# Deeper buffering of the attention weights between the softmax split, the DMA transpose and the attend matmuls

A Trainium2 kernel in raw Bass, reviewed for correctness before it was run.

## The reference

~~~python
import numpy as np
import jax
import jax.numpy as jnp
def _softmax(x, axis=-1):
    return jax.nn.softmax(x, axis=axis)
def _gelu(x):
    return jax.nn.gelu(x, approximate=True)
def _silu(x):
    return jax.nn.silu(x)
def _sigmoid(x):
    return jax.nn.sigmoid(x)
def _layernorm(x, axis=-1, eps=1e-05):
    m = jnp.mean(x, axis=axis, keepdims=True)
    v = jnp.var(x, axis=axis, keepdims=True)
    return (x - m) / jnp.sqrt(v + eps)
def _scatter_add(tgt, idx, src, axis=0):
    return tgt.at[idx].add(src)
def _segment_sum(src, seg, n):
    return jax.ops.segment_sum(src, seg, n)
kernel_name = 'mk_adj_resnorm_d2_adj_r2_614392'
def setup_inputs(seed: int=0):
    np.random.seed(seed)
    _w = jnp.asarray
    def _rec_inputs():
        import jax
        import jax.numpy as jnp
        _gk = jax.random.key(seed)
        x = -0.0001538 + 1 * jax.random.normal(jax.random.fold_in(_gk, 1), (32, 256, 384), jnp.float32)
        _w = (1.0 + jnp.arange(256, dtype=jnp.float32)) ** (-0.5)
        _w = _w / _w.mean()
        _pij = jnp.clip(0.0625 * _w[:, None] * _w[None, :], 0.0, 1.0)
        _a = jax.random.uniform(jax.random.fold_in(_gk, 2), (32, 256, 256)) < _pij
        _af = _a.astype(jnp.float32)
        adj = _af
        return (x, adj)
    x, adj = _rec_inputs()
    def _L0_gnn_setup():
        import jax, jax.numpy as jnp
        import numpy as np
        LN_EPS = 1e-12
        def _digcn_forward(hidden_state, adjacency_matrix, Wl, bl, Ws, bs, Wr, br, ln_w, ln_b):
            B, S, D = hidden_state.shape
            temper = jnp.asarray(D, jnp.float32) ** 0.5
            i = jnp.arange(S)
            upper = (i[None, :] > i[:, None]).astype(hidden_state.dtype)
            lower = (i[None, :] < i[:, None]).astype(hidden_state.dtype)
            def layer(h, params):
                wl, b_l, ws, b_s, wr, b_r, g, beta = params
                u = jnp.einsum('bid,bjd->bij', h, h) / temper
                a = jax.nn.softmax(u, axis=-1)
                delta = a * adjacency_matrix
                attn = delta / (jnp.sum(delta, axis=-1, keepdims=True) + 1e-10)
                hl = h @ wl.T + b_l
                hs = h @ ws.T + b_s
                hr = h @ wr.T + b_r
                diag_a = jnp.diagonal(attn, axis1=1, axis2=2)
                ctx = jnp.einsum('bij,bjd->bid', attn * upper, hl) + diag_a[..., None] * hs + jnp.einsum('bij,bjd->bid', attn * lower, hr)
                mean = ctx.mean(-1, keepdims=True)
                var = ctx.var(-1, keepdims=True)
                o = (ctx - mean) / jnp.sqrt(var + LN_EPS) * g + beta
                return (jax.nn.relu(o), None)
            out, _ = jax.lax.scan(layer, hidden_state, (Wl, bl, Ws, bs, Wr, br, ln_w, ln_b))
            return out
        key = jax.random.key(seed)
        ks = jax.random.split(key, 6)
        B, S, D, L = (8, 512, 384, 2)
        scale = (1.0 / D) ** 0.5
        hidden_state = jax.random.normal(ks[0], (B, S, D), jnp.float32)
        adjacency_matrix = (jax.random.uniform(ks[1], (B, S, S)) < 0.05).astype(jnp.float32)
        Wl = jax.random.normal(ks[2], (L, D, D), jnp.float32) * scale
        Ws = jax.random.normal(ks[3], (L, D, D), jnp.float32) * scale
        Wr = jax.random.normal(ks[4], (L, D, D), jnp.float32) * scale
        bl = jnp.zeros((L, D), jnp.float32)
        bs = jnp.zeros((L, D), jnp.float32)
        br = jnp.zeros((L, D), jnp.float32)
        ln_w = jnp.ones((L, D), jnp.float32)
        ln_b = jnp.zeros((L, D), jnp.float32)
        return dict(hidden_state=hidden_state, adjacency_matrix=adjacency_matrix, Wl=Wl, bl=bl, Ws=Ws, bs=bs, Wr=Wr, br=br, ln_w=ln_w, ln_b=ln_b)
    _L0_gnn_all = _L0_gnn_setup()
    _L0_gnn_in = {k: v for k, v in _L0_gnn_all.items() if k in ('Wl', 'bl', 'Ws', 'bs', 'Wr', 'br', 'ln_w', 'ln_b')}
    del _L0_gnn_all
    def _L1_gnn_setup():
        import jax, jax.numpy as jnp
        import numpy as np
        B, N, D, H = (8, 512, 384, 12)
        HD = D // H
        def _split_heads(x):
            b, n, _ = x.shape
            return x.reshape(b, n, H, HD).transpose(0, 2, 1, 3)
        key = jax.random.key(seed)
        ks = jax.random.split(key, 10)
        input_graph = jax.random.normal(ks[0], (B, N, D), dtype=jnp.float32)
        u = jax.random.uniform(ks[1], (B, N, N), dtype=jnp.float32)
        keep = jax.random.uniform(ks[2], (B, N, N)) < 0.15
        adj = jnp.where(keep, u, 0.0)
        s = 1.0 / np.sqrt(D)
        Wq = jax.random.normal(ks[3], (D, D), dtype=jnp.float32) * s
        bq = jnp.zeros((D,), dtype=jnp.float32)
        Wk = jax.random.normal(ks[4], (D, D), dtype=jnp.float32) * s
        bk = jnp.zeros((D,), dtype=jnp.float32)
        Wv = jax.random.normal(ks[5], (D, D), dtype=jnp.float32) * s
        bv = jnp.zeros((D,), dtype=jnp.float32)
        beta = jnp.asarray(0.1, dtype=jnp.float32)
        return {'input_graph': input_graph, 'adj': adj, 'Wq': Wq, 'bq': bq, 'Wk': Wk, 'bk': bk, 'Wv': Wv, 'bv': bv, 'beta': beta}
    _L1_gnn_all = _L1_gnn_setup()
    _L1_gnn_in = {k: v for k, v in _L1_gnn_all.items() if k in ('Wq', 'bq', 'Wk', 'bk', 'Wv', 'bv', 'beta')}
    del _L1_gnn_all
    return {'x': x, 'adj': adj, 'L0_gnn_Wl': _L0_gnn_in['Wl'], 'L0_gnn_bl': _L0_gnn_in['bl'], 'L0_gnn_Ws': _L0_gnn_in['Ws'], 'L0_gnn_bs': _L0_gnn_in['bs'], 'L0_gnn_Wr': _L0_gnn_in['Wr'], 'L0_gnn_br': _L0_gnn_in['br'], 'L0_gnn_ln_w': _L0_gnn_in['ln_w'], 'L0_gnn_ln_b': _L0_gnn_in['ln_b'], 'L1_gnn_Wq': _L1_gnn_in['Wq'], 'L1_gnn_bq': _L1_gnn_in['bq'], 'L1_gnn_Wk': _L1_gnn_in['Wk'], 'L1_gnn_bk': _L1_gnn_in['bk'], 'L1_gnn_Wv': _L1_gnn_in['Wv'], 'L1_gnn_bv': _L1_gnn_in['bv'], 'L1_gnn_beta': _L1_gnn_in['beta']}
def reference(x, adj, L0_gnn_Wl, L0_gnn_bl, L0_gnn_Ws, L0_gnn_bs, L0_gnn_Wr, L0_gnn_br, L0_gnn_ln_w, L0_gnn_ln_b, L1_gnn_Wq, L1_gnn_bq, L1_gnn_Wk, L1_gnn_bk, L1_gnn_Wv, L1_gnn_bv, L1_gnn_beta):
    import jax
    import jax.numpy as jnp
    def _L0_gnn_ref(hidden_state, adjacency_matrix, Wl, bl, Ws, bs, Wr, br, ln_w, ln_b):
        import jax, jax.numpy as jnp
        import numpy as np
        LN_EPS = 1e-12
        def _digcn_forward(hidden_state, adjacency_matrix, Wl, bl, Ws, bs, Wr, br, ln_w, ln_b):
            B, S, D = hidden_state.shape
            temper = jnp.asarray(D, jnp.float32) ** 0.5
            i = jnp.arange(S)
            upper = (i[None, :] > i[:, None]).astype(hidden_state.dtype)
            lower = (i[None, :] < i[:, None]).astype(hidden_state.dtype)
            def layer(h, params):
                wl, b_l, ws, b_s, wr, b_r, g, beta = params
                u = jnp.einsum('bid,bjd->bij', h, h) / temper
                a = jax.nn.softmax(u, axis=-1)
                delta = a * adjacency_matrix
                attn = delta / (jnp.sum(delta, axis=-1, keepdims=True) + 1e-10)
                hl = h @ wl.T + b_l
                hs = h @ ws.T + b_s
                hr = h @ wr.T + b_r
                diag_a = jnp.diagonal(attn, axis1=1, axis2=2)
                ctx = jnp.einsum('bij,bjd->bid', attn * upper, hl) + diag_a[..., None] * hs + jnp.einsum('bij,bjd->bid', attn * lower, hr)
                mean = ctx.mean(-1, keepdims=True)
                var = ctx.var(-1, keepdims=True)
                o = (ctx - mean) / jnp.sqrt(var + LN_EPS) * g + beta
                return (jax.nn.relu(o), None)
            out, _ = jax.lax.scan(layer, hidden_state, (Wl, bl, Ws, bs, Wr, br, ln_w, ln_b))
            return out
        return _digcn_forward(hidden_state, adjacency_matrix, Wl, bl, Ws, bs, Wr, br, ln_w, ln_b)
    def _L1_gnn_ref(input_graph, adj, Wq, bq, Wk, bk, Wv, bv, beta):
        import jax, jax.numpy as jnp
        import numpy as np
        B, N, D, H = (8, 512, 384, 12)
        HD = D // H
        def _split_heads(x):
            b, n, _ = x.shape
            return x.reshape(b, n, H, HD).transpose(0, 2, 1, 3)
        q = _split_heads(input_graph @ Wq + bq)
        k = _split_heads(input_graph @ Wk + bk)
        v = _split_heads(input_graph @ Wv + bv)
        scores = jnp.einsum('bhqd,bhkd->bhqk', q, k) / jnp.sqrt(jnp.asarray(HD, input_graph.dtype))
        adj_e = adj[:, None, :, :]
        scores = scores + beta * adj_e
        scores = jnp.where(adj_e > 0, scores, jnp.asarray(-9000000000000000.0, scores.dtype))
        probs = jax.nn.softmax(scores, axis=-1)
        out = jnp.einsum('bhqk,bhkd->bhqd', probs, v)
        return out.transpose(0, 2, 1, 3).reshape(input_graph.shape[0], input_graph.shape[1], D)
    x = _layernorm(x + _L0_gnn_ref(x, adj, L0_gnn_Wl, L0_gnn_bl, L0_gnn_Ws, L0_gnn_bs, L0_gnn_Wr, L0_gnn_br, L0_gnn_ln_w, L0_gnn_ln_b), axis=-1)
    x = _layernorm(x + _L1_gnn_ref(x, adj, L1_gnn_Wq, L1_gnn_bq, L1_gnn_Wk, L1_gnn_bk, L1_gnn_Wv, L1_gnn_bv, L1_gnn_beta), axis=-1)
    return x
_drawn_inputs = setup_inputs
def setup_inputs(seed=0):
    import zlib
    import numpy as np
    out = dict(_drawn_inputs(seed))
    spreads = {'L0_gnn_bl': (0.0, 0.1),
     'L0_gnn_bs': (0.0, 0.1),
     'L0_gnn_br': (0.0, 0.1),
     'L0_gnn_ln_w': (1.0, 0.2),
     'L0_gnn_ln_b': (0.0, 0.1),
     'L1_gnn_bq': (0.0, 0.319),
     'L1_gnn_bk': (0.0, 0.8),
     'L1_gnn_bv': (0.0, 0.1)}
    factors = {}
    for name, (base, spread) in spreads.items():
        noise = np.random.default_rng([zlib.crc32(name.encode()), seed]).standard_normal(out[name].shape)
        drawn = base * np.exp(spread * noise) if base else spread * noise
        out[name] = jnp.asarray(drawn.astype(out[name].dtype))
    for name, factor in factors.items():
        out[name] = (out[name] * factor).astype(out[name].dtype)
    return out
~~~

## The kernel before

This version passed the check below.

Parts that the change does not touch are left out, as marked.

~~~python
from contextlib import ExitStack
import numpy as np
import concourse.bass as bass
from concourse import mybir
F32 = mybir.dt.float32
F32R = mybir.dt.float32r
BF16 = mybir.dt.bfloat16
F16 = mybir.dt.float16
ALU = mybir.AluOpType
ACT = mybir.ActivationFunctionType
AX = mybir.AxisListType
P = 128
NH = 12
VP = 3
VC = 33
SLOTS = 3
EPS_GRAPH = 1e-12
EPS_NORM = 1e-5
EPS_ATTN = 1e-10
MASKED = -9000000000000000.0
BIG = 3.0e38
PARTS = ((0, 0), (0, 1), (1, 0))
HEADS = (0, 4, 8, 9, 1, 5, 2, 6, 10, 11, 3, 7)
ORDER = {
    "pe": """
        a_proj.2-1 scores.7-1 a_proj.3-1 attend.4-1 a_proj.4-1 a_proj.5-1 attend.5-1 scores.8-1 scores.9-1
        turn_y.0-1 turn_y.1-1 a_mix.0-1 turn_y.2-1 attend.6-1 scores.10-1 a_mix.1-1 attend.7-1 q.0 q.1
        scores.11-1 attend.8-1 q.2 k.0 attend.9-1 turn_h.0 k.1 k.2 turn_h.1 v.0 turn_h.2 v.1 attend.10-1
        turn_x.0 attend.11-1 b_scores.0 turn_x.1 scores.0 scores.1 b_proj.0 b_proj.1 turn_x.2 b_proj.2
        scores.2 b_proj.3 b_turn.0 b_proj.4 b_proj.5 scores.3 scores.4 a_scores.0 b_mix.0 attend.0 scores.5
        attend.1 b_mix.1 a_proj.0 a_proj.1 attend.2 a_turn.0 scores.6 attend.3""",
    "act": """
        a_proj.2-1 scores.7-1 weights.6-1 a_proj.3-1 b_norm2.0-1 a_proj.4-1 weights.7-1 b_out.0-1 a_proj.5-1
        turn_y.0-1 scores.8-1 turn_y.1-1 weights.8-1 scores.9-1 turn_y.2-1 weights.9-1 scores.10-1 q.0
        h_norm.0 q.1 weights.10-1 h_apply.0 q.2 scores.11-1 k.0 weights.11-1 turn_h.0 k.1 k.2 turn_h.1
        turn_h.2 v.0 turn_x.0 v.1 turn_x.1 scores.0 b_proj.0 weights.0 b_scores.0 b_proj.1 scores.1 weights.1
        turn_x.2 b_proj.2 b_proj.3 scores.2 weights.2 b_turn.0 c_norm.0 b_proj.4 b_proj.5 c_apply.0 c_store.0
        scores.3 weights.3 a_scores.0 scores.4 b_norm.0 weights.4 a_proj.0 b_apply.0 a_proj.1 scores.5
        weights.5 a_turn.0 scores.6""",
    "dve": """
        scores.7-1 b_resid.0-1 b_resid.1-1 b_norm2.0-1 weights.6-1 b_out.0-1 a_turn.0-1 weights.7-1 a_proj.4-1
        scores.8-1 a_proj.5-1 turn_y.0-1 attend.5-1 scores.9-1 turn_y.1-1 weights.8-1 a_mix.0-1 scores.10-1
        turn_y.2-1 weights.9-1 a_mix.1-1 h_norm.0 attend.7-1 q.0 h_apply.0 q.1 scores.11-1 weights.10-1 q.2
        k.0 weights.11-1 turn_h.0 k.1 attend.9-1 k.2 turn_h.1 turn_h.2 attend.11-1 turn_x.0 v.0 scores.0 v.1
        b_scores.0 turn_x.1 b_proj.0 weights.0 scores.1 b_proj.1 b_mask.0 scores.2 c_stat.1 weights.1 c_stat.0
        c_norm.0 turn_x.2 weights.2 b_turn.0 c_apply.0 scores.3 b_proj.4 b_proj.5 scores.4 a_scores.0
        weights.3 b_mix.0 a_mask.0 b_mix.1 b_norm.0 attend.1 b_apply.0 weights.4 scores.5 a_proj.0 a_proj.1
        attend.3 weights.5 scores.6""",
    "pool": """
        b_apply.0-1 a_turn.0-1 q.0 v.0 c_sum.0 v.1 b_turn.0 q.2""",
    "sp": """
        weights.6-1 a_x.0 weights.7-1 weights.8-1 c_adj.0 weights.9-1 weights.10-1 weights.11-1 q_stack.0
        k_stack.0 k_stack.3 b_adj.0 q_stack.1 q_stack.2 weights.0 k_stack.1 b_x.0 weights.1 a_adj.0 k_stack.2
        weights.2 weights.3 q_stack.3 weights.4 weights.5""",
}
SPLITS = {
# ... lines 57 to 65 left out
STAGE_D = ("c_sum", "c_stat", "c_norm", "c_apply", "c_store")
STAGE_C = ("q", "k", "v", "scores", "weights", "attend", "c_adj", "q_stack", "k_stack")
def schedule(engine, t, batches):
    steps = []
    for word in ORDER[engine].split():
# ... lines 71 to 76 left out
        else:
            stage = 0 if name.startswith("a_") or name == "turn_x" else 1
        at = t - int(late or 0)
        if 0 <= at - stage < batches:
            steps.append((name, int(k), at))
    return steps
def graph_attention_kernel(nc, x, adj, wl, ws, wr, bl, bs, br, ln_w, ln_b,
                           wq, wk, wv, bq, bk, bv, beta, out):
    NB, S, D = x.shape
    NT = S // P
    NC = D // P
    HD = D // NH
    HPG = P // HD
    LAYERS = wl.shape[0]
    TEMPER = float(D) ** -0.5
    SCALE = float(HD) ** -0.5
# ... lines 93 to 96 left out
    with ExitStack() as ctx:
        def sb(name, shape, dt=F32):
            return ctx.enter_context(nc.sbuf_tensor(name, shape, dt))
        def bank(name):
            return ctx.enter_context(nc.psum_tensor(name, [P, 512], F32))
        def sem(name):
            return ctx.enter_context(nc.semaphore(name))
# ... lines 104 to 115 left out
        beta_col = sb("beta_col", [P, 1])
        x_in = sb("x_in", [P, NT, D])
        adj_in = sb("adj_in", [P, NT, S])
        hT_ac = [sb(f"hT_ac{p}", [P, NC, S], F32R) for p in "hl"]
        hT_b = [sb(f"hT_b{p}", [P, NC, S], F32R) for p in "hl"]
        expu = sb("expu", [P, NT, S])
        attT = [sb(f"attT{p}", [P, NT, S], F32R) for p in "hl"]
        up = [sb(f"up{p}", [P, NT, P], F32R) for p in "hl"]
        low = [sb(f"low{p}", [P, NT, P], F32R) for p in "hl"]
        hlr = [sb(f"hlr{p}", [P, NT, 2, D], F32R) for p in "hl"]
        self_part = sb("self_part", [P, NT, D])
        mixed = sb("mixed", [P, NT, D])
        normed = sb("normed", [P, NT, D])
        y_in = sb("y_in", [P, NT, D])
        res = sb("res", [P, NT, D])
        bias_adj = sb("bias_adj", [P, NT, S])
        qk_hi = sb("qk_hi", [P, 2, NC, S], F32R)
        qk_lo = sb("qk_lo", [P, 2, NC, S], F32R)
        q_st = sb("q_st", [P, NH, S], F32R)
        k_st = sb("k_st", [P, NH, S], F32R)
        v_parts = sb("v_parts", [P, NT, NH, VP, VC], BF16)
        v_rest = sb("v_rest", [P, NT, D])
        neg_adj = v_rest[:, :, 0:S]
        halves = sb("halves", [P, 2, NT, 2, S], F16)
        pT = sb("pT", [P, 2, 4 * NT, P], F16)
        result = sb("result", [P, NT, D])
        att = result[:, :, :].rearrange("p i (h d) -> p i h d", h=NH)
        pairs = sb("pairs", [P, 40, NT])
        places = iter(range(40))
        def pair():
            return pairs[:, next(places), :]
        negmax = pair()
        ubias = pair()
        zsum = pair()
        ssum = pair()
        diag = pair()
        inv_s = {k: pair() for k in "ab"}
        hmin = sb("hmin", [P, NT, NH])
        hinv = sb("hinv", [P, NT, NH])
        norms = ("a", "b", "y", "c")
        stats = {k: sb(f"stats_{k}", [P, NT, 6]) for k in norms}
        mv = {k: sb(f"mv_{k}", [P, NT, 2]) for k in norms}
        var = {k: pair() for k in "ab"}
        var.update({k: mv[k][:, :, 1] for k in "yc"})
        eps = {"a": EPS_GRAPH, "b": EPS_GRAPH, "y": EPS_NORM, "c": EPS_NORM}
        shift = {k: pair() for k in norms}
        inv_s2 = {k: pair() for k in "ab"}
        eps_col = {EPS_GRAPH: sb("eps_graph", [P, 1]), EPS_NORM: sb("eps_norm", [P, 1])}
        lnv = {k: pair() for k in norms}
        y0 = {k: pair() for k in norms}
        tmp = {k: pair() for k in norms}
        rstd = {k: pair() for k in norms}
        def flat(ap):
            return ap.rearrange("p i j -> p (i j)")[:, 0:D]
        staging = [halves[:, b, :, :, :].rearrange("p i a s -> p (i a s)").bitcast(F32)[:, 0:D] for b in range(2)]
        staging += [flat(bias_adj[:, :, :])]
        staging += [y_in[:, i, :] for i in range(NT)] + [pT[:, :, :, :].rearrange("p b g q -> p (b g q)").bitcast(F32)[:, 0:D]]
        staging += [buf[:, i, :] for buf in (res, result, v_rest) for i in range(NT)]
        BATCH = 3 * NC
        bank_w = [bank("bank_w0"), bank("bank_w1")]
        bank_u = bank("bank_u")
        bank_t = bank("bank_t")
        bank_m = bank("bank_m")
        bank_s = [bank("bank_s0"), bank("bank_s1")]
        bank_o = bank("bank_o")
        s_setup = sem("s_setup")
        s_const = sem("s_const")
        s_stage = [sem(f"s_stage{n}") for n in range(3)]
        s_w_hi, s_split = sem("s_w_hi"), sem("s_split")
        s_pool_c = sem("s_pool_c")
        s_xa, s_xb = sem("s_xa"), sem("s_xb")
        s_adj = {k: sem(f"s_adj_{k}") for k in "abc"}
        s_tx_pe, s_tx_hi, s_tx_lo = sem("s_tx_pe"), sem("s_tx_hi"), sem("s_tx_lo")
        s_th_pe, s_th_f, s_th_lo = sem("s_th_pe"), sem("s_th_f"), sem("s_th_lo")
        s_ty_pe, s_ty_hi, s_ty_lo = sem("s_ty_pe"), sem("s_ty_hi"), sem("s_ty_lo")
        s_u, s_ub, s_exp, s_em = sem("s_u"), sem("s_ub"), sem("s_exp"), sem("s_em")
        s_proj, s_proj_hi, s_proj_rd = sem("s_proj"), sem("s_proj_hi"), sem("s_proj_rd")
        s_at, s_at_hi, s_at_lo, s_cut = sem("s_at"), sem("s_at_hi"), sem("s_at_lo"), sem("s_cut")
        s_mix, s_mix_rd = sem("s_mix"), sem("s_mix_rd")
        s_var = {k: sem(f"s_var_{k}") for k in norms}
        s_ln = {k: sem(f"s_ln_{k}") for k in norms}
        s_y0 = {k: sem(f"s_y0_{k}") for k in norms}
        s_self, s_diag = sem("s_self"), sem("s_diag")
        s_shift = {k: sem(f"s_shift_{k}") for k in norms}
        s_scaled, s_affine, s_affine_mid = sem("s_scaled"), sem("s_affine"), sem("s_affine_mid")
        s_csum, s_csum_mid = sem("s_csum"), sem("s_csum_mid")
        s_h1, s_resid, s_y = sem("s_h1"), sem("s_resid"), sem("s_y")
        s_res, s_badj = sem("s_res"), sem("s_badj")
        s_qk, s_qk_hi, s_qk_lo = sem("s_qk"), sem("s_qk_hi"), sem("s_qk_lo")
        s_stack = {k: [sem(f"s_stack_{k}{r}") for r in range(HPG)] for k in "qk"}
        s_v, s_v_hi, s_v_rd, s_v_all, s_v_mid = sem("s_v"), sem("s_v_hi"), sem("s_v_rd"), sem("s_v_all"), sem("s_v_mid")
        s_sc, s_msk, s_prob = sem("s_sc"), sem("s_msk"), sem("s_prob")
        s_pt, s_pt_hi, s_pt_lo = [sem("s_pt0"), sem("s_pt1")], sem("s_pt_hi"), sem("s_pt_lo")
        s_pv, s_att = sem("s_pv"), sem("s_att")
        s_out_ok, s_out = sem("s_out_ok"), sem("s_out")
        s_dve, s_pool = sem("s_dve"), sem("s_pool")
        def wait(eng, s, count):
            if count > 0:
                eng.wait_ge(s, count)
        STACKED = 16 * SLOTS
        def layer_a(t):
            return 2 * t
        def layer_b(t):
            return 2 * t - 1
        def run(steps, todo):
            for name, k, at in todo:
                if name in steps:
                    steps[name](at, k)
        def pipeline(eng, order, body):
            latest = max(int(word.partition("-")[2] or 0) for word in ORDER[order].split())
            anchors = SPLITS.get(order, "").split()
            for t in range(NB + 3 + latest):
                todo = []
                for name, k, at in schedule(order, t, NB):
                    if order == "pe" and (name, k, at) in (("b_proj", 0, 1), ("q", 0, 2)):
                        todo.append(("split", at, t))
                    if order == "pool" and (name, k, at) == ("q", 0, 2):
                        todo.append(("split", at, t))
                    todo.append((name, k, at))
                    if order == "dve" and (name, k, at) == ("turn_x", 2, 0):
                        todo.append(("constants", 0, t))
                    for piece, anchor in enumerate(anchors):
                        if anchor == f"{name}.{k}" and at == (0, 0, 1)[piece // BATCH]:
                            todo.append(("split", piece, t))
                body(t, todo)
        block = ctx.enter_context(nc.Block())
        @block.sync
        def _(sp):
            def stack(t, side, r):
                c = t - 2
                if r == 0:
                    wait(sp, s_qk_lo, NC * (2 * c + side + 1))
                for slot in range(SLOTS):
                    part = (qk_hi, (qk_lo, qk_hi)[side], (qk_hi, qk_lo)[side])[slot]
                    sp.dma_start((q_st, k_st)[side][slot * HD:(slot + 1) * HD, r::HPG, :].bitcast(F32),
                                 part[r * HD:(r + 1) * HD, side, :, :].bitcast(F32)).then_inc(s_stack["qk"[side]][r], 16)
            def c_adj(t, _k):
                wait(sp, s_em, 2 * (layer_a(t - 1) + 1) if t <= NB
                     else 2 * (layer_b(t - 1) + 1))
                sp.dma_start(adj_in[:, :, :], adj_v[t - 2]).then_inc(s_adj["c"], 16)
            def a_x(t, _k):
                wait(sp, s_resid, (t - 1) * NT)
                if t == 1:
                    sp.wait_ge(s_tx_pe, NC)
                sp.dma_start(x_in[:, :, :], x_v[t]).then_inc(s_xa, 16)
            def b_adj(t, _k):
                if t >= 2:
                    wait(sp, s_badj, t - 1)
                else:
                    wait(sp, s_em, 2 * (layer_a(t - 1) + 1))
                sp.dma_start(adj_in[:, :, :], adj_v[t - 1]).then_inc(s_adj["b"], 16)
                if t == 1:
                    load(2)
            def b_x(t, _k):
                if t < NB:
                    wait(sp, s_tx_pe, NC * (t + 1))
                else:
                    wait(sp, s_resid, (t - 1) * NT)
                sp.dma_start(x_in[:, :, :], x_v[t - 1]).then_inc(s_xb, 16)
            def a_adj(t, _k):
                if t >= 1:
                    wait(sp, s_em, 2 * (layer_b(t) + 1))
                sp.dma_start(adj_in[:, :, :], adj_v[t]).then_inc(s_adj["a"], 16)
            def weights(t, k):
                s = t - 2
                sp.wait_ge(s_pt_lo, NH * s + k + 1)
                wait(sp, s_pv, NH * s + k - 1)
                sp.dma_start_transpose(pT[:, k % 2, :, :], halves[:, k % 2, :, :, :].rearrange("p i a s -> p (i a s)")
                                       ).then_inc(s_pt[k % 2], 16)
            def load(n):
                mats = [w[n] for w in (wl, ws, wr)] if n < LAYERS else (wq, wk, wv)
                for k in range(BATCH):
                    q = BATCH * n + k
                    wait(sp, s_split, q - len(staging) + 1)
                    sp.dma_start(staging[q % len(staging)], mats[k // NC][k % NC * P:(k % NC + 1) * P, :]
                                 ).then_inc(s_stage[n], 16)
            steps = {
                "c_adj": c_adj, "a_x": a_x, "b_adj": b_adj, "b_x": b_x, "a_adj": a_adj, "weights": weights,
                "q_stack": lambda t, r: stack(t, 0, r), "k_stack": lambda t, r: stack(t, 1, r),
            }
            def body_and_weights(t, todo):
                run(steps, todo)
                for n in {0: (0, 1)}.get(t, ()):
                    load(n)
            pipeline(sp, "sp", body_and_weights)
            sp.wait_ge(s_out, 16 * NB)
        @block.tensor
        def _(pe):
            def mm(dst, lhsT, rhs, start, stop):
                return nc.tensor.matmul(dst, lhsT, rhs, start=start, stop=stop)
            def turn_x(t, k):
                pe.wait_ge(s_xa, 16 * (t + 1))
                wait(pe, s_th_lo, NC * t) if k == 0 else None
                wait(pe, s_tx_lo, NC * t + k)
                for i in range(NT):
                    last = nc.tensor.transpose(bank_t[:, i * P:(i + 1) * P], x_in[:, i, k * P:(k + 1) * P], ident[:, :])
                last.then_inc(s_tx_pe, 1)
            def turn_h(t, k):
                pe.wait_ge(s_h1, NT * t)
# ... lines 315 to 318 left out
                for i in range(NT):
                    last = nc.tensor.transpose(bank_t[:, i * P:(i + 1) * P], normed[:, i, k * P:(k + 1) * P], ident[:, :])
                last.then_inc(s_th_pe, 1)
            def turn_y(t, k):
                pe.wait_ge(s_y, NT * t)
# ... lines 324 to 328 left out
                for i in range(NT):
                    last = nc.tensor.transpose(bank_t[:, i * P:(i + 1) * P], y_in[:, i, k * P:(k + 1) * P], ident[:, :])
                last.then_inc(s_ty_pe, 1)
            def graph_scores(n, hT, ready):
                ready()
                wait(pe, s_at_lo, n)
                for i in range(NT):
                    for c in range(NC):
                        for a, b in PARTS:
                            last = mm(bank_u[:, i * S:(i + 1) * S], hT[a][:, c, i * P:(i + 1) * P], hT[b][:, c, :],
                                      c == 0 and (a, b) == PARTS[0], c == NC - 1 and (a, b) == PARTS[-1])
                last.then_inc(s_u, 1)
            def a_scores(t, _k):
                graph_scores(layer_a(t), hT_ac, lambda: pe.wait_ge(s_tx_lo, NC * (t + 1)))
            def b_scores(t, _k):
                graph_scores(layer_b(t), hT_b, lambda: pe.wait_ge(s_th_lo, NC * t))
            def projection(n, layer, hT, j):
# ... lines 346 to 350 left out
                for c in range(NC):
                    for a, b in PARTS:
                        mm(bank_w[i][:, 0:D], hT[a][:, c, i * P:(i + 1) * P], w_graph[layer][b][:, c, m, :],
                           c == 0 and (a, b) == PARTS[0], False)
                mm(bank_w[i][:, 0:D], pick_bias[:, LAYERS * m + layer, :], bias_rows[:, :], False, True).then_inc(s_proj, 1)
            def a_proj(t, j):
                if j < 2:
# ... lines 358 to 370 left out
            def graph_turn(n):
                pe.wait_ge(s_em, 2 * (n + 1))
                for j in range(NT):
                    for i in range(NT):
                        last = nc.tensor.transpose(bank_u[:, j * S + i * P:j * S + (i + 1) * P],
                                                   expu[:, i, j * P:(j + 1) * P], ident[:, :])
                last.then_inc(s_at, 1)
            def mix(n, i):
                pe.wait_ge(s_cut, n + 1)
# ... lines 380 to 384 left out
                for src, jb, ib, j, side in terms:
                    for a, b in PARTS:
                        w = src[a][:, jb, :] if ib is None else src[a][:, jb, ib * P:(ib + 1) * P]
                        last = mm(bank_m[:, 0:D], w, hlr[b][:, j, side, :], count == 0, count == 8)
                        count += 1
                last.then_inc(s_mix, 1)
            def qk(t, side, g):
                s, j = t - 2, NC * side + g
# ... lines 393 to 399 left out
                for c in range(NC):
                    for a, b in PARTS:
                        last = mm(bank_w[j % 2][:, 0:S], w_qkv[a][:, c, side, g * P:(g + 1) * P], hT_ac[b][:, c, :],
                                  c == 0 and (a, b) == PARTS[0], c == NC - 1 and (a, b) == PARTS[-1])
                last.then_inc(s_qk, 1)
            def v(t, i):
                s = t - 2
                pe.wait_ge(s_qk_lo, 6 * s + 5 + i)
                for c in range(NC):
                    for a, b in PARTS:
                        last = mm(bank_w[i][:, 0:D], hT_ac[a][:, c, i * P:(i + 1) * P], w_qkv[b][:, c, 2, :],
                                  c == 0 and (a, b) == PARTS[0], c == NC - 1 and (a, b) == PARTS[-1])
                last.then_inc(s_v, 1)
            def scores(t, k):
                s, h = t - 2, HEADS[k]
                if h < HPG:
                    pe.wait_ge(s_stack["q"][h], STACKED * (s + 1))
                    pe.wait_ge(s_stack["k"][h], STACKED * (s + 1))
                elif HEADS[k - 1] % HPG != h % HPG:
                    pe.wait_ge(s_stack["q"][h % HPG], STACKED * (s + 1))
                    pe.wait_ge(s_stack["k"][h % HPG], STACKED * (s + 1))
                wait(pe, s_pt_lo, NH * s + k - 1)
                for i in range(NT):
                    last = mm(bank_s[k % 2][:, i * S:(i + 1) * S], q_st[0:SLOTS * HD, h, i * P:(i + 1) * P],
                              k_st[0:SLOTS * HD, h, :], True, True)
                last.then_inc(s_sc, 1)
            def attend(t, k):
                s, h, b = t - 2, HEADS[k], k % 2
                pe.wait_ge(s_pt[b], 16 * (NH // 2 * s + k // 2 + 1))
                if k == 0:
                    pe.wait_ge(s_v_all, NT * (s + 1))
                if b == 0:
                    wait(pe, s_att, NH // 2 * s + k // 2)
                for i in range(NT):
                    at = (2 * i + b) * VP * VC
                    for j in range(NT):
                        vp = v_parts[:, j, h, :, :].rearrange("p a d -> p (a d)")
                        mm(bank_o[:, at:at + VP * VC], pT[:, b, 4 * i + j, :], vp, j == 0, False)
                        last = mm(bank_o[:, at:at + 2 * VC], pT[:, b, 4 * i + 2 + j, :], vp[:, 0:2 * VC],
                                  False, j == NT - 1)
                last.then_inc(s_pv, 1)
            steps = {
                "split": lambda t, n: pe.wait_ge(s_setup, n + 1),
                "turn_x": turn_x, "turn_h": turn_h, "turn_y": turn_y,
                "a_scores": a_scores, "b_scores": b_scores, "a_proj": a_proj, "b_proj": b_proj,
                "a_turn": lambda t, k: graph_turn(layer_a(t)), "b_turn": lambda t, k: graph_turn(layer_b(t)),
                "a_mix": lambda t, k: mix(layer_a(t), k), "b_mix": lambda t, k: mix(layer_b(t), k),
                "q": lambda t, k: qk(t, 0, k), "k": lambda t, k: qk(t, 1, k), "v": v, "scores": scores, "attend": attend,
            }
            pe.wait_ge(s_pool_c, 5)
            pipeline(pe, "pe", lambda t, todo: run(steps, todo))
        @block.scalar
        def _(act):
            nc.scalar.preload_act_table_set("natural_log_exp_and_others")
            for m, b in enumerate((bl, bs, br)):
                for half in range(2):
                    act.dma_start(self_part[32 * half + LAYERS * m:32 * half + LAYERS * (m + 1), 0, :], b
                                  ).then_inc(s_const, 16)
            for col, v in ((q_bias, bq), (k_bias, bk), (g1_col, ln_w[0, :]), (b1_col, ln_b[0, :])):
                act.dma_start(col[:, :], v.rearrange("(g p) -> p g", p=P), allow_slow_non_contiguous=True
                              ).then_inc(s_const, 16)
            for row, v in ((v_bias, bv), (g2_row, ln_w[1, :]), (b2_row, ln_b[1, :]), (beta_col, beta)):
                act.dma_start(row[:, :], v.partition_broadcast(P)).then_inc(s_const, 16)
            def split(_t, piece):
# ... lines 464 to 466 left out
                w = (w_graph[0], w_graph[1], w_qkv)[n]
                nc.scalar.activation(w[0][:, k % NC, k // NC, :], staging[piece % len(staging)], ACT.Copy).then_inc(s_w_hi, 1)
            def turn_x(t, k):
                act.wait_ge(s_tx_pe, NC * t + k + 1)
# ... lines 471 to 523 left out
            def b_out(t, _k):
                if t != 1:
                    act.wait_ge(s_res, t - 1)
                scaled(y_in, normed, "y", t - 1, s_y)
            def c_apply(t, _k):
                scaled(result, result, "c", t - 3, s_out_ok)
# ... lines 530 to 536 left out
                act.wait_ge(s_qk, 6 * s + j + 1)
                if g == 0:
                    for r in range(HPG):
                        wait(act, s_stack["qk"[side]][r], STACKED * s)
                nc.scalar.activation(qk_hi[:, side, g, :], bank_w[j % 2][:, 0:S], ACT.Identity,
                                     bias=(q_bias, k_bias)[side][:, g:g + 1]).then_inc(s_qk_hi, 1)
            def v(t, i):
                s = t - 2
                act.wait_ge(s_v, NT * s + i + 1)
                if i == 0:
                    wait(act, s_pv, NH * s)
                nc.scalar.activation(v_parts[:, i, :, 0, 0:HD], bank_w[i][:, 0:D].rearrange("p (h d) -> p h d", h=NH),
                                     ACT.Copy).then_inc(s_v_hi, 1)
            def scores(t, k):
                s = t - 2
                bank = bank_s[k % 2]
                act.wait_ge(s_msk, NT * (NH * s + k + 1))
                for i in range(NT):
                    nc.scalar.activation(bank[:, i * S:(i + 1) * S], bank[:, i * S:(i + 1) * S], ACT.Exp,
                                         bias=hmin[:, i, k:k + 1], scale=-1.0).then_inc(s_prob, 1)
            def weights(t, k):
                s = t - 2
                act.wait_ge(s_prob, NT * (NH * s + k + 1))
                wait(act, s_pt[k % 2], 16 * (NH // 2 * s + k // 2))
                nc.scalar.activation(halves[:, k % 2, :, 0, :], bank_s[k % 2][:, :].rearrange("p (i s) -> p i s", i=NT),
                                     ACT.Copy).then_inc(s_pt_hi, 1)
            steps = {
                "split": split, "turn_x": turn_x, "turn_h": turn_h, "turn_y": turn_y,
                "a_scores": lambda t, k: graph_exp(layer_a(t)), "b_scores": lambda t, k: graph_exp(layer_b(t)),
                "a_proj": lambda t, k: proj_hi(layer_a(t), k), "b_proj": lambda t, k: proj_hi(layer_b(t), k),
                "a_turn": lambda t, k: graph_turn(layer_a(t)), "b_turn": lambda t, k: graph_turn(layer_b(t)),
                "h_norm": lambda t, k: root("a", t - 1), "b_norm": lambda t, k: root("b", t - 1),
                "b_norm2": lambda t, k: root("y", t - 1), "b_apply": b_apply, "h_apply": h_apply, "b_out": b_out, "c_apply": c_apply, "c_norm": c_norm, "c_store": c_store,
                "q": lambda t, k: qk(t, 0, k), "k": lambda t, k: qk(t, 1, k), "v": v, "scores": scores, "weights": weights,
            }
            pipeline(act, "act", lambda t, todo: run(steps, todo))
        @block.vector
        def _(dve):
            ve = nc.vector
            links = [0]
            def mark(ins):
                ins.then_inc(s_dve, 1)
                links[0] += 1
            def settle():
                dve.wait_ge(s_dve, links[0])
            def link(ins):
                mark(ins)
                settle()
            def constants(_t, _k):
# ... lines 586 to 595 left out
                link(ve.tensor_tensor(bias_rows[32:32 + rows, :], self_part[32:32 + rows, 0, :],
                                      bias_rows[32:32 + rows, :], ALU.subtract))
                link(ve.tensor_scalar(beta_col[:, :], beta_col[:, :], 1.0 / SCALE, None, ALU.mult))
            def split(_t, piece):
                n, k = piece // BATCH, piece % BATCH
                w = (w_graph[0], w_graph[1], w_qkv)[n]
                dve.wait_ge(s_w_hi, piece + 1)
                ve.tensor_tensor(w[1][:, k % NC, k // NC, :], staging[piece % len(staging)],
                                 w[0][:, k % NC, k // NC, :], ALU.subtract).then_inc(s_split, 1)
                if k == BATCH - 1:
                    dve.wait_ge(s_split, piece + 1)
                    dve.sem_inc(s_setup, 1)
            def turn_x(t, k):
                dve.wait_ge(s_tx_hi, NC * t + k + 1)
                ve.tensor_tensor(hT_ac[1][:, k, :], bank_t[:, 0:S], hT_ac[0][:, k, :], ALU.subtract).then_inc(s_tx_lo, 1)
            def turn_y(t, k):
                dve.wait_ge(s_ty_hi, NC * (t - 1) + k + 1)
                ve.tensor_tensor(hT_ac[1][:, k, :], bank_t[:, 0:S], hT_ac[0][:, k, :], ALU.subtract).then_inc(s_ty_lo, 1)
            def turn_h(t, k):
                dve.wait_ge(s_th_f, 2 * (NC * (t - 1) + k + 1))
                ve.tensor_tensor(hT_b[1][:, k, :], bank_t[:, 0:S], hT_b[0][:, k, :], ALU.subtract).then_inc(s_th_lo, 1)
            def graph_scores(n):
                dve.wait_ge(s_u, n + 1)
# ... lines 619 to 636 left out
            def projection(n, j):
                m, i = j // 2, j % 2
                if m != 1:
                    dve.wait_ge(s_proj_hi, 4 * n + (j if m == 0 else j - 2) + 1)
                    ve.tensor_tensor(hlr[1][:, i, m // 2, :], bank_w[i][:, 0:D], hlr[0][:, i, m // 2, :],
                                     ALU.subtract).then_inc(s_proj_rd, 1)
            def graph_turn(n):
                dve.wait_ge(s_at_hi, n + 1)
                ve.tensor_tensor(attT[1][:, :, :].rearrange("p j i -> p (j i)"), bank_u[:, :],
                                 attT[0][:, :, :].rearrange("p j i -> p (j i)"), ALU.subtract).then_inc(s_at_lo, 1)
            def mix(n, i, k):
                dve.wait_ge(s_mix, 2 * n + i + 1)
# ... lines 649 to 693 left out
            def qk(t, side, g):
                s, j = t - 2, NC * side + g
                dve.wait_ge(s_qk_hi, 6 * s + j + 1)
                ve.scalar_tensor_tensor(qk_lo[:, side, g, :], bank_w[j % 2][:, 0:S],
                                        (q_bias, k_bias)[side][:, g:g + 1], qk_hi[:, side, g, :],
                                        ALU.add, ALU.subtract).then_inc(s_qk_lo, 1)
            def v(t, i):
                s = t - 2
                dve.wait_ge(s_v_hi, NT * s + i + 1)
                if i == 0:
                    dve.wait_ge(s_badj, s + 1)
                ve.tensor_tensor(v_rest[:, i, :].rearrange("p (h d) -> p h d", h=NH),
                                 bank_w[i][:, 0:D].rearrange("p (h d) -> p h d", h=NH),
                                 v_parts[:, i, :, 0, 0:HD], ALU.subtract).then_inc(s_v_rd, 1)
            def scores(t, k):
                s = t - 2
                dve.wait_ge(s_sc, NH * s + k + 1)
                if k == 0:
                    dve.wait_ge(s_badj, s + 1)
                for i in range(NT):
                    ve.tensor_tensor_reduce(bank_s[k % 2][:, i * S:(i + 1) * S], bank_s[k % 2][:, i * S:(i + 1) * S], bias_adj[:, i, :],
                                            -SCALE, BIG, ALU.add, ALU.min, hmin[:, i, k:k + 1]).then_inc(s_msk, 1)
            def weights(t, k):
                dve.wait_ge(s_pt_hi, NH * (t - 2) + k + 1)
                ve.tensor_tensor(halves[:, k % 2, :, 1, :], bank_s[k % 2][:, :].rearrange("p (i s) -> p i s", i=NT), halves[:, k % 2, :, 0, :], ALU.subtract
                                 ).then_inc(s_pt_lo, 1)
            def attend(t, k):
                s, a, b = t - 2, HEADS[k - 1], HEADS[k]
                if k == 1:
                    wait(dve, s_out, 16 * s)
                dve.wait_ge(s_pv, NH * s + k + 1)
                parts = bank_o[:, 0:NT * 2 * VP * VC].rearrange("p (i h a d) -> p i h d a", i=NT, h=2, a=VP)
                ve.reciprocal(hinv[:, :, a:b + 1:b - a], parts[:, :, :, HD, 0])
                ve.tensor_reduce(att[:, :, a:b + 1:b - a, :], parts[:, :, :, 0:HD, :], AX.X, ALU.add).then_inc(s_att, 1)
            def c_stat(t, i):
                dve.wait_ge(s_csum, NT * (t - 3) + i + 1)
                mark(ve.bn_stats(stats["c"][:, i, :], result[:, i, :]))
            def c_norm(t, _k):
                settle()
                for i in range(NT):
                    ve.bn_aggr(mv["c"][:, i, :], stats["c"][:, i, :]).then_inc(s_var["c"], 1)
            def c_apply(t, _k):
                refine("c", t - 3)
                shifted("c")
            def a_mask(t, _k):
                graph_mask(layer_a(t), "a", 16 * (t + 1))
            def b_mask(t, _k):
                graph_mask(layer_b(t), "b", 16 * t)
# ... lines 742 to 755 left out
        def _(pool):
# ... lines 757 to 760 left out
            pool.wait_ge(s_pool_c, 3)
            gp.memset(v_parts[:, :, :, 0, HD:VC], 1.0).then_inc(s_pool_c, 1)
            gp.affine_select(out=ident[:, :], in_=ident[:, :], pattern=[[-1, P]], compare_op=ALU.is_equal, fill=0.0,
                             base=0, channel_multiplier=1).then_inc(s_pool_c, 1)
# ... lines 765 to 774 left out
            def q(t, g):
                s = t - 2
                if g == 0:
                    pool.wait_ge(s_adj["c"], 16 * (s + 1))
                    wait(pool, s_msk, NT * NH * s)
                    wait(pool, s_v_all, NT * s)
                    gp.tensor_scalar(neg_adj[:, :, :], adj_in[:, :, :], 0.0, MASKED / SCALE, ALU.is_le, ALU.mult
# ... lines 782 to 786 left out
                if g == 2:
                    pool.wait_ge(s_y, NT * (s + 1))
                    wait(pool, s_csum, NT * s)
                    gp.tensor_tensor(res[:, :, :], y_in[:, :, :], v_bias[:, :].unsqueeze(1).to_broadcast([P, NT, D]),
                                     ALU.add).then_inc(s_res, 1)
            def b_apply(t, _k):
# ... lines 793 to 799 left out
            def c_sum(t, _k):
                s = t - 3
                pool.wait_ge(s_att, NH // 2 * (s + 1))
                for i in range(NT):
                    gp.tensor_tensor(att[:, i, :, :], att[:, i, :, :],
                                     hinv[:, i, :].unsqueeze(2).to_broadcast([P, NH, HD]), ALU.mult).then_inc(s_csum_mid, 1)
                for i in range(NT):
                    pool.wait_ge(s_csum_mid, NT * s + i + 1)
                    gp.tensor_tensor(result[:, i, :], result[:, i, :], res[:, i, :], ALU.add).then_inc(s_csum, 1)
            def v(t, i):
                s = t - 2
                pool.wait_ge(s_v_rd, NT * s + i + 1)
                wait(pool, s_pv, NH * s)
                rest = v_rest[:, i, :].rearrange("p (h d) -> p h d", h=NH)
                gp.tensor_copy(v_parts[:, i, :, 1, 0:HD], rest).then_inc(s_v_mid, 1)
                pool.wait_ge(s_v_mid, NT * s + i + 1)
                gp.tensor_tensor(v_parts[:, i, :, 2, 0:HD], rest, v_parts[:, i, :, 1, 0:HD], ALU.subtract).then_inc(s_v_all, 1)
            steps = {
                "a_turn": lambda t, k: graph_turn(layer_a(t)), "b_turn": lambda t, k: graph_turn(layer_b(t)),
# ... lines 819 to 822 left out
_WEIGHTS_T = ("L0_gnn_Wl", "L0_gnn_Ws", "L0_gnn_Wr")
_INS = ["x", "adj", "L0_gnn_Wl", "L0_gnn_Ws", "L0_gnn_Wr", "L0_gnn_bl", "L0_gnn_bs", "L0_gnn_br",
        "L0_gnn_ln_w", "L0_gnn_ln_b", "L1_gnn_Wq", "L1_gnn_Wk", "L1_gnn_Wv", "L1_gnn_bq", "L1_gnn_bk",
        "L1_gnn_bv", "L1_gnn_beta"]
def kernel(**inputs):
    import concourse.bacc as _bacc
    from concourse.bass_utils import run_bass_kernel_spmd as _run
    nc = _bacc.Bacc("TRN2", target_bir_lowering=False, num_devices=1)
    arrays, args = {}, []
    for name in _INS:
# ... lines 833 to 839 left out
        args.append(nc.dram_tensor(f"in_{name}", a.shape, mybir.dt.from_np(a.dtype), kind="ExternalInput").ap())
    shape = arrays["in_x"].shape
    args.append(nc.dram_tensor("out_0", shape, F32, kind="ExternalOutput").ap())
# ... lines 843 to 846 left out
~~~

## The change

The softmax weights of each head are split into fp16 high and low parts in `halves`, transposed by DMA into `pT`, and multiplied with `v_parts` on the tensor engine. The change gives both buffers three slots instead of two, named by `SPLIT` and `TURNED`, with one completion semaphore per `pT` slot. The split of one head, the transposes of neighbouring heads and the attend matmuls of earlier heads can then overlap further. The score banks and the output bank keep their two-way alternation.

~~~diff
--- before.py
+++ after.py
@@ -19,8 +19,9 @@
 EPS_ATTN = 1e-10
 MASKED = -9000000000000000.0
 BIG = 3.0e38
 PARTS = ((0, 0), (0, 1), (1, 0))
+TURNED, SPLIT = 3, 3
 HEADS = (0, 4, 8, 9, 1, 5, 2, 6, 10, 11, 3, 7)
 ORDER = {
     "pe": """
         a_proj.2-1 scores.7-1 a_proj.3-1 attend.4-1 a_proj.4-1 a_proj.5-1 attend.5-1 scores.8-1 scores.9-1
@@ -135,10 +136,10 @@
         k_st = sb("k_st", [P, NH, S], F32R)
         v_parts = sb("v_parts", [P, NT, NH, VP, VC], BF16)
         v_rest = sb("v_rest", [P, NT, D])
         neg_adj = v_rest[:, :, 0:S]
-        halves = sb("halves", [P, 2, NT, 2, S], F16)
-        pT = sb("pT", [P, 2, 4 * NT, P], F16)
+        halves = sb("halves", [P, SPLIT, NT, 2, S], F16)
+        pT = sb("pT", [P, TURNED, 4 * NT, P], F16)
         result = sb("result", [P, NT, D])
         att = result[:, :, :].rearrange("p i (h d) -> p i h d", h=NH)
         pairs = sb("pairs", [P, 40, NT])
         places = iter(range(40))
@@ -168,9 +169,9 @@
         def flat(ap):
             return ap.rearrange("p i j -> p (i j)")[:, 0:D]
         staging = [halves[:, b, :, :, :].rearrange("p i a s -> p (i a s)").bitcast(F32)[:, 0:D] for b in range(2)]
         staging += [flat(bias_adj[:, :, :])]
-        staging += [y_in[:, i, :] for i in range(NT)] + [pT[:, :, :, :].rearrange("p b g q -> p (b g q)").bitcast(F32)[:, 0:D]]
+        staging += [y_in[:, i, :] for i in range(NT)] + [pT[:, 0:2, :, :].rearrange("p b g q -> p (b g q)").bitcast(F32)[:, 0:D]]
         staging += [buf[:, i, :] for buf in (res, result, v_rest) for i in range(NT)]
         BATCH = 3 * NC
         bank_w = [bank("bank_w0"), bank("bank_w1")]
         bank_u = bank("bank_u")
@@ -204,9 +205,9 @@
         s_qk, s_qk_hi, s_qk_lo = sem("s_qk"), sem("s_qk_hi"), sem("s_qk_lo")
         s_stack = {k: [sem(f"s_stack_{k}{r}") for r in range(HPG)] for k in "qk"}
         s_v, s_v_hi, s_v_rd, s_v_all, s_v_mid = sem("s_v"), sem("s_v_hi"), sem("s_v_rd"), sem("s_v_all"), sem("s_v_mid")
         s_sc, s_msk, s_prob = sem("s_sc"), sem("s_msk"), sem("s_prob")
-        s_pt, s_pt_hi, s_pt_lo = [sem("s_pt0"), sem("s_pt1")], sem("s_pt_hi"), sem("s_pt_lo")
+        s_pt, s_pt_hi, s_pt_lo = [sem(f"s_pt{b}") for b in range(TURNED)], sem("s_pt_hi"), sem("s_pt_lo")
         s_pv, s_att = sem("s_pv"), sem("s_att")
         s_out_ok, s_out = sem("s_out_ok"), sem("s_out")
         s_dve, s_pool = sem("s_dve"), sem("s_pool")
         def wait(eng, s, count):
@@ -278,11 +279,11 @@
                 sp.dma_start(adj_in[:, :, :], adj_v[t]).then_inc(s_adj["a"], 16)
             def weights(t, k):
                 s = t - 2
                 sp.wait_ge(s_pt_lo, NH * s + k + 1)
-                wait(sp, s_pv, NH * s + k - 1)
-                sp.dma_start_transpose(pT[:, k % 2, :, :], halves[:, k % 2, :, :, :].rearrange("p i a s -> p (i a s)")
-                                       ).then_inc(s_pt[k % 2], 16)
+                wait(sp, s_pv, NH * s + k - TURNED + 1)
+                sp.dma_start_transpose(pT[:, k % TURNED, :, :], halves[:, k % SPLIT, :, :, :].rearrange("p i a s -> p (i a s)")
+                                       ).then_inc(s_pt[k % TURNED], 16)
             def load(n):
                 mats = [w[n] for w in (wl, ws, wr)] if n < LAYERS else (wq, wk, wv)
                 for k in range(BATCH):
                     q = BATCH * n + k
@@ -424,19 +425,19 @@
                               k_st[0:SLOTS * HD, h, :], True, True)
                 last.then_inc(s_sc, 1)
             def attend(t, k):
                 s, h, b = t - 2, HEADS[k], k % 2
-                pe.wait_ge(s_pt[b], 16 * (NH // 2 * s + k // 2 + 1))
+                pe.wait_ge(s_pt[k % TURNED], 16 * (NH // TURNED * s + k // TURNED + 1))
                 if k == 0:
                     pe.wait_ge(s_v_all, NT * (s + 1))
                 if b == 0:
                     wait(pe, s_att, NH // 2 * s + k // 2)
                 for i in range(NT):
                     at = (2 * i + b) * VP * VC
                     for j in range(NT):
                         vp = v_parts[:, j, h, :, :].rearrange("p a d -> p (a d)")
-                        mm(bank_o[:, at:at + VP * VC], pT[:, b, 4 * i + j, :], vp, j == 0, False)
-                        last = mm(bank_o[:, at:at + 2 * VC], pT[:, b, 4 * i + 2 + j, :], vp[:, 0:2 * VC],
+                        mm(bank_o[:, at:at + VP * VC], pT[:, k % TURNED, 4 * i + j, :], vp, j == 0, False)
+                        last = mm(bank_o[:, at:at + 2 * VC], pT[:, k % TURNED, 4 * i + 2 + j, :], vp[:, 0:2 * VC],
                                   False, j == NT - 1)
                 last.then_inc(s_pv, 1)
             steps = {
                 "split": lambda t, n: pe.wait_ge(s_setup, n + 1),
@@ -556,10 +557,11 @@
                                          bias=hmin[:, i, k:k + 1], scale=-1.0).then_inc(s_prob, 1)
             def weights(t, k):
                 s = t - 2
                 act.wait_ge(s_prob, NT * (NH * s + k + 1))
-                wait(act, s_pt[k % 2], 16 * (NH // 2 * s + k // 2))
-                nc.scalar.activation(halves[:, k % 2, :, 0, :], bank_s[k % 2][:, :].rearrange("p (i s) -> p i s", i=NT),
+                last = NH * s + k - SPLIT
+                wait(act, s_pt[last % TURNED], 16 * (last // TURNED + 1))
+                nc.scalar.activation(halves[:, k % SPLIT, :, 0, :], bank_s[k % 2][:, :].rearrange("p (i s) -> p i s", i=NT),
                                      ACT.Copy).then_inc(s_pt_hi, 1)
             steps = {
                 "split": split, "turn_x": turn_x, "turn_h": turn_h, "turn_y": turn_y,
                 "a_scores": lambda t, k: graph_exp(layer_a(t)), "b_scores": lambda t, k: graph_exp(layer_b(t)),
@@ -714,9 +716,10 @@
                     ve.tensor_tensor_reduce(bank_s[k % 2][:, i * S:(i + 1) * S], bank_s[k % 2][:, i * S:(i + 1) * S], bias_adj[:, i, :],
                                             -SCALE, BIG, ALU.add, ALU.min, hmin[:, i, k:k + 1]).then_inc(s_msk, 1)
             def weights(t, k):
                 dve.wait_ge(s_pt_hi, NH * (t - 2) + k + 1)
-                ve.tensor_tensor(halves[:, k % 2, :, 1, :], bank_s[k % 2][:, :].rearrange("p (i s) -> p i s", i=NT), halves[:, k % 2, :, 0, :], ALU.subtract
+                ve.tensor_tensor(halves[:, k % SPLIT, :, 1, :], bank_s[k % 2][:, :].rearrange("p (i s) -> p i s", i=NT),
+                                 halves[:, k % SPLIT, :, 0, :], ALU.subtract
                                  ).then_inc(s_pt_lo, 1)
             def attend(t, k):
                 s, a, b = t - 2, HEADS[k - 1], HEADS[k]
                 if k == 1:
~~~

## The check

The check is the build for the chip, then a run in the instruction-level simulator with its race detector on. The run must end, and the outputs must be finite and agree with the reference within bounds. The ways it can end:

A. it passes
B. a data race: two accesses to the same memory (SBUF, PSUM or DRAM) that nothing orders, a PSUM bank conflict among them
C. a semaphore race: a wait that different increments can meet, or an increment or clear that is not ordered with a wait and can change what the wait sees
D. deadlock or hang: instructions wait on each other for ever, whether the build finds the cycle, the simulator stops, or the run times out
E. NaN or inf turns up in an output or on the way
F. wrong values: finite, but they differ from the reference by more than the check allows
G. a read of memory that was never written or still holds another tile's data, or an access out of bounds
H. the build refuses the kernel: no space, an operand or instruction that the hardware rules do not allow, or a check of the builder such as low-precision accumulation
I. the chip stops the program with an error

## The review, before the run

**`pT` slots.** The SP transpose writes slot `k % 3` and the attend matmuls read it. The reuse guard is `wait(sp, s_pv, NH * s + k - TURNED + 1)`, which is 12s+k-2. That value is reached when attend k-3, the slot's last reader, has finished. For s=0 and k≤2 the count is not positive and the slot is fresh. The read side waits for `16 * (NH // TURNED * s + k // TURNED + 1)`. With 12 heads each slot gets exactly four transposes per batch, so k=11, s=1 needs 16·(4+3+1)=128, the eighth transpose on slot 2. Slot numbering survives the batch boundary because 12 is a multiple of 3.

**`halves` slots.** ACT writes the high part, DVE the low part, and the DMA reads both. ACT waits for transpose `last = NH*s + k - SPLIT` on `s_pt[last % TURNED]`, count `16 * (last // TURNED + 1)`. For last = -3, -2, -1, Python floor division gives -1, the count is 0, and the helper skips the wait. For last = 0 it waits for 16 on slot 0. At s=1, k=0, last = 9 gives slot 0 and count 64, which is correct. DVE writes the low part after `s_pt_hi`, so it inherits this order. The DMA waits for `s_pt_lo`.

**Semaphore mixing.** A second transpose on the same `s_pt[b]` cannot start early. Transpose k+3 needs `s_pv` from attend k, which itself waited for transpose k in full. It also needs ACT's split k+3, which waited for the same count. No wait can be filled by increments of two transposes in flight. `s_pt_lo`, `s_pt_hi` and `s_pv` each have one incrementing engine, in rising order in every list of `ORDER`.

**Parts left at two.** `bank_s[k % 2]` is still guarded by `wait(pe, s_pt_lo, NH * s + k - 1)`. `bank_o` still uses `b = k % 2` for columns, and even heads wait on `s_att`. The mixed indices in `attend` are consistent: `b` selects output columns and `k % TURNED` selects the operand and semaphore.

**Deadlock.** The changed reuse waits ask for older events than before (k-3 in place of k-2), and the attend wait still asks for transpose k. Program orders are unchanged, so no new cycle can arise.

**Orderings lost by looser waits.** ACT used to learn through the transposes that attend k-4 was done. `v_parts` does not rely on that: ACT and Pool both wait on `s_pv` at `NH * s`. `q_st` and `k_st` are rewritten after `s_pt_lo` of head 11 and after `s_qk_lo`, and both follow the last score matmuls. The visible `x_in` and `adj_in` loads have their own waits. `hinv` and `att` are protected by `s_out` and by DVE's own `s_pv` wait.

**Staging overlay.** Weight loading uses `halves` slots 0 and 1 and the first 384 fp32 of `pT[:, 0:2]`, 1536 of slot 0's 2048 bytes. PE waits for all 27 pieces through `s_setup` before the first q projection, so splits precede the first use as attention buffers. The third slots are not staged, and are fully written before any read.

**Space, the least trusted place.** Each buffer grows by 2048 bytes per partition. Visible tensors total about 118,200 bytes. Six weight tensors inferred from their indexing add 82,944. Identity, bias selector, bias rows and broadcast rows add about 9,800. The total is near 211,000 with padding. The Trainium skill's SBUF page gives about 208 KiB usable, which is 212,992 bytes. It fits with under 2 KiB to spare, but some declarations are not shown. One more semaphore brings the count to about 93 of the 256 on the core, of which some are reserved.

**Transposes.** All come from the SP queue, so there is still one transposing stream. Shapes, dtype and 2048-byte slot offsets are unchanged. The arithmetic is also unchanged.

Chances: A 87%, B 4%, C 1%, D 1%, E 0.5%, F 1%, G 0.5%, H 4.5%, I 0.5%.

Forecast: A

## The result

The version passed the check. It also gave the right result on a Trainium2 chip.

## Which parts matter

Each of these was run through the same check:

- the change without its part at lines 208 to 208 (from `s_pt, s_pt_hi, s_pt_lo = [sem("s_pt0"), sem("s_pt1")], sem("s_pt_hi"),`) of the kernel before: was refused by the build ("IndexError: list index out of range /   line 241, in pipeline: body(t, todo) /   line 298, in body_and_weights: run(steps, todo)")
- the change without its part at lines 282 to 428 (from `wait(sp, s_pv, NH * s + k - 1)`) of the kernel before: failed with a data race ("RaceCondition: Single-core race (core 0) / READ(halves) without proper synchronization with prior op WRITE(halves) which is Activation instruction #137, but this READ is only synchronized with Activation instructions through #134. The current op is SDMA packets on HWDGE queue of SP (qSPDynamicHW) engines 0,1,2,3,4,5,6,7,8,9,10,11,12,13,14,15 (#61 on engine 0). / Prior Instruction I-19242 : ACT Activation wait:S[s_pt0]>=16 out=[dt.float16@halves_set:[[3072, 128], [512, 2], [1, 256]]] in=[dt.float32@bank_s1_set:[[512, 128], [1, 512]], 0, 1, 0] func=Activat")
- the change without its part at lines 560 to 718 (from `wait(act, s_pt[k % 2], 16 * (NH // 2 * s + k // 2))`) of the kernel before: read memory that it had not written, or went out of bounds ("RuntimeError: Attempt to read data for sbuf tensor halves (id: 50) accessed memory that's uninitialized")

## Why

The change holds because every slot index, semaphore index and count on the path from `halves` to `pT` to the attend matmuls moved from two to three together. What still has two copies kept `k % 2`.

**`halves`, written by ACT and DVE, read by the SP transpose.** ACT computes `last = NH * s + k - SPLIT` and waits for `16 * (last // TURNED + 1)` on `s_pt[last % TURNED]`. That is the full increment of the slot's previous transpose. For `last` of -3 to -1 the count is 0 and `wait` skips it. For k=3, s=0 it is 16 on slot 0. DVE has no reuse wait of its own; it follows ACT through `s_pt_hi`, and SP follows DVE through `s_pt_lo`.

Two runs decide this place. With the old SP part and the old `s_pt` wait in PE's `attend` (by the line numbers, the matmul operands at `k % TURNED` stayed new), the detector reported the transpose's READ of `halves` as unordered with an ACT WRITE that carries `wait:S[s_pt0]>=16` and reads `bank_s1`. Only `last` = 0, so k=3, gives that wait, and k=3 does use `bank_s[1]`. It writes slot 0. The old SP code also reads slot 0 at k=2, and the wait on slot 0's first transpose does not cover that read. That the report names the k=2 read is inferred: the k=4 read waits for the split of head 4, which comes after the write.

With the old ACT and DVE parts, splits land only in slots 0 and 1. The transpose at k=2 then reads slot 2, which nothing wrote. This fits the uninitialised read of `halves` that was reported.

**`pT`, written by SP, read by PE.** `wait(sp, s_pv, NH * s + k - TURNED + 1)` is 12s+k-2, which is reached when attend k-3 is done. One less would let a transpose overwrite a slot still being read (not run). PE waits for `16 * (NH // TURNED * s + k // TURNED + 1)`. This is exact because 3 divides 12, so each slot takes four transposes a batch and numbering restarts at slot 0.

Had `NH // 2` and `k // 2` stayed in that wait, with the semaphore index changed, attend 2 of the first batch would wait for 32 on `s_pt[2]`. The second transpose there belongs to k=5. It needs `s_pv` at 3, and attend 2 itself raises it to 3, so both would wait for ever (not run).

**Semaphores.** Each slot has its own. With the old two-element `s_pt` the build stopped with `IndexError: list index out of range` in the SP stream, which shows the missing third entry and not what a shared semaphore would do. Transpose k+3 on one semaphore needs attend k, which waited for transpose k in full, so increments of two transposes never mix.

**What rightly stayed at two.** `b = k % 2` still picks the columns of `bank_o` and the `s_att` wait. With b=2 the offset `(2 * i + b) * VP * VC` at i=0 would equal that of i=1, b=0 (not run). `bank_s[k % 2]` is still guarded by `s_pt_lo`.

**Staging.** All weight pieces are split before the first `q`, through `s_setup`. The edit to `pT[:, 0:2, :, :]` selects the same first 384 floats as the old expression, so by the code it changes nothing (not run).

**Not settled.** No run left out the buffer sizes, the constants, the staging edit or the operand index of the attend matmuls. The build accepted the space, but the exact margin is unknown. No run shows whether the third slot saves time.

## On a chip

This version also gave the right result on a Trainium2 chip, so agreement there is shown for that run. Other interleavings of DMA and engines on the chip, and any gain in speed, are not shown by that run. The Trainium skill's page on DMA bandwidth and descriptors warns that transposes on two streams can silently corrupt each other; by the code shown, every DMA transpose here is issued from SP.

## The review in hindsight

The forecast of A was right. The deciding step was treating each slot as a loop of its own, with numbers: attend k-3 behind `s_pv` at 12s+k-2, transpose k-3 behind `last // TURNED + 1`, negative `last` giving a count of 0, and k=11, s=1 giving 128 on slot 2. Two of the left-out runs fit this: with old and new numbering side by side, one raced and one read unwritten bytes. No run tested a wrong count by itself.

The review also separated what had to stay at two, the output columns and the score banks, from what moved.

Its least trusted place, SBUF space, rested on sizes inferred for tensors whose declarations are not shown. It said so, and the build accepted the kernel. It did not say that the staging edit picks the same bytes as before, a small omission with no effect on the forecast.

## What to carry to other kernels

When a ring gets more slots, list every index, semaphore and count that names a slot, on every engine, and check that all moved together; here one side left at two gave a race in one run and an uninitialised read in another. Where DMAs into several slots can be in flight together and each is waited for by itself, give each slot its own semaphore, and wait for the full multiple of 16 that the slot's own trip count gives. Check that the slot's next transfer cannot start before the waits on the last one have passed. Check that the slot count divides the trips per outer loop, or that the slot index and the count are both taken over the whole run. The DMA skill page supports the semaphore rule, since two transfers in flight on one semaphore can satisfy a wait early.
